# A change to a kernel

A Trainium2 kernel in raw Bass. Each change is traced through the code before it is run; then its result is given, and at the end why.

## The inputs

From the reference program:

~~~python
kernel_name = 'mk_conv_seq_d1_conv_nchw512_04e874'
_drawn_inputs = setup_inputs
def setup_inputs(seed: int = 0):
    np.random.seed(seed)
    _w = jnp.asarray
    def _rec_inputs():
        import jax
        import jax.numpy as jnp
        _gk = jax.random.key(seed)
        x = 7.22e-05 + 1 * jax.random.normal(jax.random.fold_in(_gk, 1), (16, 512, 32, 32), jnp.float32)
        return x
    x = _rec_inputs()
    def _L0_conv_setup():
        import jax, jax.numpy as jnp
        import numpy as np
        NUM_GROUPS = 32
        EPS = 1e-06
        def group_norm(x, gamma, beta):
            B, C, H, W = x.shape
            xg = x.reshape(B, NUM_GROUPS, C // NUM_GROUPS, H, W)
            mean = xg.mean(axis=(2, 3, 4), keepdims=True)
            var = xg.var(axis=(2, 3, 4), keepdims=True)
            xn = ((xg - mean) * jax.lax.rsqrt(var + EPS)).reshape(B, C, H, W)
            return xn * gamma[None, :, None, None] + beta[None, :, None, None]
        def conv1x1(x, w, b):
            return jnp.einsum('bchw,oc->bohw', x, w) + b[None, :, None, None]
        key = jax.random.key(seed)
        B, C, H, W = (16, 512, 32, 32)
        ks = jax.random.split(key, 12)
        s = 1.0 / np.sqrt(C)
        return {'x': jax.random.normal(ks[0], (B, C, H, W), dtype=jnp.float32), 'gn_gamma': jnp.ones((C,), dtype=jnp.float32), 'gn_beta': jnp.zeros((C,), dtype=jnp.float32), 'wq': jax.random.normal(ks[1], (C, C), dtype=jnp.float32) * s, 'bq': jnp.zeros((C,), dtype=jnp.float32), 'wk': jax.random.normal(ks[2], (C, C), dtype=jnp.float32) * s, 'bk': jnp.zeros((C,), dtype=jnp.float32), 'wv': jax.random.normal(ks[3], (C, C), dtype=jnp.float32) * s, 'bv': jnp.zeros((C,), dtype=jnp.float32), 'wp': jax.random.normal(ks[4], (C, C), dtype=jnp.float32) * s, 'bp': jnp.zeros((C,), dtype=jnp.float32)}
    _L0_conv_all = _L0_conv_setup()
    _L0_conv_in = {k: v for k, v in _L0_conv_all.items() if k in ('gn_gamma', 'gn_beta', 'wq', 'bq', 'wk', 'bk', 'wv', 'bv', 'wp', 'bp', )}
    del _L0_conv_all
    return {
        "x": x,
        "L0_conv_gn_gamma": _L0_conv_in["gn_gamma"],
        "L0_conv_gn_beta": _L0_conv_in["gn_beta"],
        "L0_conv_wq": _L0_conv_in["wq"],
        "L0_conv_bq": _L0_conv_in["bq"],
        "L0_conv_wk": _L0_conv_in["wk"],
        "L0_conv_bk": _L0_conv_in["bk"],
        "L0_conv_wv": _L0_conv_in["wv"],
        "L0_conv_bv": _L0_conv_in["bv"],
        "L0_conv_wp": _L0_conv_in["wp"],
        "L0_conv_bp": _L0_conv_in["bp"],
    }
def setup_inputs(seed=0):
    import zlib
    import numpy as np
    out = dict(_drawn_inputs(seed))
    spreads = {'L0_conv_gn_gamma': (1.0, 0.551),
     'L0_conv_gn_beta': (0.0, 0.1),
     'L0_conv_bq': (0.0, 0.8),
     'L0_conv_bk': (0.0, 0.8),
     'L0_conv_bv': (0.0, 0.1),
     'L0_conv_bp': (0.0, 0.1)}
    factors = {}
    for name, (base, spread) in spreads.items():
        noise = np.random.default_rng([zlib.crc32(name.encode()), seed]).standard_normal(out[name].shape)
        drawn = base * np.exp(spread * noise) if base else spread * noise
        out[name] = jnp.asarray(drawn.astype(out[name].dtype))
    for name, factor in factors.items():
        out[name] = (out[name] * factor).astype(out[name].dtype)
    return out
~~~

## The kernel

This version passes the check below. Parts that the changes do not touch are left out, as marked.

~~~python
from contextlib import ExitStack
import numpy as np
import concourse.bass as bass
from concourse import mybir
F32 = mybir.dt.float32
F32R = mybir.dt.float32r
ALU = mybir.AluOpType
ACT = mybir.ActivationFunctionType
AX = mybir.AxisListType
GAMMA, BETA, BQ, BK, BV, BP = range(6)
LEFT = {name: n for n, name in enumerate(("A11", "A12", "A22", "S1", "S2", "S3", "S4"))}
SPLIT = {name: n + 1 for n, name in enumerate(("A22", "S1", "A11", "S3", "S2", "A12", "S4"))}
RAW = {name: n + 1 for n, name in enumerate(("S1", "S3", "S2", "S4"))}
RIGHT = {name: n for n, name in enumerate(("T1", "T3", "T2", "T4"))}
def build(nc, x, wq, wk, wv, wpt, vecs, scratch, out):
    B, C, N = x.shape
    P = 128
    KC = C // P
    KH = KC // 2
    NT = N // P
    HN = N // 2
    HT = NT // 2
    GROUP = C // 32
    EPS = 1e-6
    SCALE = float(C) ** -0.5
    BN_OUT = 6
    Q = 32
    NQ = P // Q
    PAIRS = NT // 2
    GW = HN // 2
    WARM_UP = 5
    STAT_STEPS = 12
    LOWEST = -3.0e38
    def tile_of(n):
        return n // 2 + HT * (n % 2)
    def at_start(b):
        return isinstance(b, int) and b == 0
    ctx = ExitStack()
    with ctx:
        def sb(name, shape, dt=F32):
            return ctx.enter_context(nc.sbuf_tensor(name, shape, dt))
        def sem(name):
            return ctx.enter_context(nc.semaphore(name))
        x_hi = sb("x_hi", [P, KC, N], F32R)
        x_lo = sb("x_lo", [P, KC, N], F32R)
        tv_hi = sb("tv_hi", [P, NT, C], F32R)
        tv_lo = sb("tv_lo", [P, NT, C], F32R)
        g_hi = sb("g_hi", [P, KC, C], F32R)
        g_lo = sb("g_lo", [P, KC, C], F32R)
        m_hi = sb("m_hi", [P, KC, C], F32R)
        m_lo = sb("m_lo", [P, KC, C], F32R)
        with ExitStack() as early:
            w_q, w_k, w_v, w_pt = [early.enter_context(nc.sbuf_tensor(n, [P, KC, C], F32))
                                   for n in ("w_q", "w_k", "w_v", "w_pt")]
            bias_dot = early.enter_context(nc.sbuf_tensor("bias_dot", [P, 3, C], F32))
        up_hi = sb("up_hi", [P, 2, NT * HN], F32R)
        up_lo = sb("up_lo", [P, 2, NT * HN], F32R)
        x_in = sb("x_in", [P, KC, N])
        prob = sb("prob", [P, 2, N])
        blocks_in = sb("blocks_in", [P, 2, N])
        blocks_out = sb("blocks_out", [P, N])
# ... lines 62 to 66 left out
        u_bias = sb("u_bias", [P, KC])
# ... lines 68 to 72 left out
        k_const = sb("k_const", [P, 1])
# ... lines 74 to 93 left out
        row_max = sb("row_max", [P, 2])
# ... lines 95 to 97 left out
        ps = ctx.enter_context(nc.psum_tensor("ps", [P, 8, HN], F32))
# ... lines 99 to 101 left out
        s_wv, s_wpt = sem("s_wv"), sem("s_wpt")
# ... lines 103 to 110 left out
        s_const = sem("s_const")
        s_var_eps = sem("s_var_eps")
        s_rstd = sem("s_rstd")
        s_kdot = sem("s_kdot")
        s_bdot = sem("s_bdot")
        s_g, s_m = sem("s_g"), sem("s_m")
        s_u = sem("s_u")
        s_prod = {n: sem(f"s_prod{n}") for n in range(1, 8)}
        s_v = sem("s_v")
        s_vfree = sem("s_vfree")
        s_o = sem("s_o")
        s_whi = sem("s_whi")
        s_xhi = sem("s_xhi")
        s_thi = sem("s_thi")
        s_w12 = sem("s_w12")
        s_uhi = sem("s_uhi")
        s_s1, s_s12, s_s125 = sem("s_s1"), sem("s_s12"), sem("s_s125")
        s_exp = sem("s_exp")
        s_pthi = sem("s_pthi")
        s_vhi = sem("s_vhi")
        s_wlo = sem("s_wlo")
# ... lines 132 to 135 left out
        s_bias = sem("s_bias")
# ... lines 137 to 140 left out
        s_xlo = sem("s_xlo")
        s_traw = sem("s_traw")
        s_tlo = sem("s_tlo")
        s_raw = sem("s_raw")
        s_ulo = sem("s_ulo")
        s_e11, s_e22, s_e21 = sem("s_e11"), sem("s_e22"), sem("s_e21")
        s_max12 = sem("s_max12")
        s_rmax = sem("s_rmax")
# ... lines 149 to 154 left out
        s_res = sem("s_res")
        block = ctx.enter_context(nc.Block())
        def image_rows(ap, b, chunk):
            return ap[bass.ds(b, 1), chunk * P:(chunk + 1) * P, :].rearrange("a p i -> p (a i)")
# ... lines 159 to 161 left out
        def by_half(ap):
            return ap.rearrange("p (s n) -> p s n", s=2)
        def half_of(buf, n):
            return buf[:, n // 2, n % 2 * HN:(n % 2 + 1) * HN]
        def left_all(operand, name, kk):
            at = (LEFT[name] * KH + kk) * GW
            return operand[:, :, at:at + GW]
        def left_tile(operand, name, kk, p):
            at = (LEFT[name] * KH + kk) * GW + p % 2 * P
            return operand[:, p // 2, at:at + P]
        def right(xs, tvs, name, kk):
            if name in RIGHT:
                return tvs[:, RIGHT[name] * KH + kk, :]
            k, half = int(name[1]) - 1, int(name[2]) - 1
            return xs[:, KH * k + kk, half * HN:(half + 1) * HN]
        def pt_tile(operand, n):
            at = (n // 2 % 2 + 2 * (n % 2)) * P
            keys = operand[:, n // HT, :].rearrange("p (t i) -> p t i", t=NT)[:, :, at:at + P]
            return keys.rearrange("p t (q a) -> p t q a", a=Q)
        def fetched(n):
            return blocks_in[:, n % 2, :].rearrange("p (q t a) -> p t q a", q=NQ, t=NT)
# ... lines 183 to 189 left out
        def res_b(g):
            return half_of(blocks_in, g)
        def key_half(k, half):
            return x_in[:, k, half * HN:(half + 1) * HN]
        def t_raw(name, kk, first):
            n = RIGHT[name] * KH + kk
            if first:
                return half_of(blocks_in if n >= 4 else prob, n % 4)
            return key_half(*{"T1": (kk, 0), "T3": (kk, 1), "T2": (KH + kk, 1), "T4": (KH + kk, 0)}[name])
        def bank_of(p, name):
            return ps[:, p % 2 * 4 + ("E11", "E12", "E21", "E22").index(name), :]
        @block.sync
        def _(sp):
# ... lines 203 to 231 left out
            def body(b, has_next):
                if has_next:
                    sp.wait_ge(s_tlo, 8 * b + 8)
                    if at_start(b):
                        sp.wait_ge(s_dotq, 2)
                    for k in range(KC):
                        sp.dma_start(x_in[:, k, :], image_rows(x, b + 1, k)).then_inc(s_x[k], 16)
                for n in range(NT):
                    if n == NT - 1:
                        load_a(b, 0)
                        load_a(b, 1)
                    spill(b, n)
                    fetch(b, n)
                for g in range(KC):
                    load_b(b, g)
                store_a(b, 0)
                load_a(b, 2)
                store_a(b, 1)
                load_a(b, 3)
                store_a(b, 2)
                store_a(b, 3)
                for g in range(KC):
                    store_b(b, g)
            sp.dma_start(vec[:], vecs).then_inc(s_vec, 16)
            for k in range(KC):
                sp.dma_start(w_q[:, k, :], wq[k * P:(k + 1) * P, :]).then_inc(s_wq[k], 16)
            sp.dma_start(w_pt[:], wpt.rearrange("(k p) c -> p k c", p=P)).then_inc(s_wpt, 16)
            for k in range(0, KC, 2):
                sp.dma_start(x_in[:, k, :], image_rows(x, 0, k)).then_inc(s_x[k], 16)
            body(0, True)
            with nc.sync.Fori(1, B - 1) as b:
                body(b, True)
            body(B - 1, False)
            for g in range(2):
                sp.wait_ge(s_out_a[g], 16 * 2 * B)
            sp.wait_ge(s_out_b, 16 * KC * B)
        @block.gpsimd
        def _(pool):
# ... lines 270 to 285 left out
        def _(pe):
            def three(acc, left_hi, left_lo, right_hi, right_lo, start, stop, adds=False):
                nc.tensor.matmul(acc, left_hi, right_hi, start=start, stop=False, skip_group_check=adds)
                nc.tensor.matmul(acc, left_hi, right_lo, start=False, stop=False, skip_group_check=adds)
                return nc.tensor.matmul(acc, left_lo, right_hi, start=False, stop=stop, skip_group_check=adds)
            def u_turn(b, kk, i):
                if at_start(b):
                    pe.wait_ge(s_wlo, KC * kk + i + 1)
                else:
                    if kk == 0 and i == 0:
                        pe.wait_ge(s_xlo, KC * b + KC)
                    pe.wait_ge(s_res, 2 * KC * b - 2 * KC + KC * kk + i + 1)
                chunk = kk + KH * (i % 2)
                half = (1, 1, 0, 0)[i]
                cols = slice(chunk * P, (chunk + 1) * P)
                pix = slice(half * HN, (half + 1) * HN)
                for k in range(KC):
                    if at_start(b) and kk == 0 and i == 0:
                        pe.wait_ge(s_xlo, k + 1)
                    last = three(ps[:, 4 * kk + i, :], g_hi[:, k, cols], g_lo[:, k, cols], x_hi[:, k, pix],
                                 x_lo[:, k, pix], k == 0, k == KC - 1)
                last.then_inc(s_u, 1)
            def operands(b, p, left=None, rhs=None):
                if p == 0 and left:
                    pe.wait_ge(s_ulo, 14 * b + 7 + SPLIT[left])
                if p == 0 and rhs:
                    pe.wait_ge(s_tlo, 8 * b + KH * RIGHT[rhs] + KH)
# ... lines 313 to 368 left out
            def o_by_key(b, grp):
                pe.wait_ge(s_ptlo, NT * b + HT * grp + HT)
                for j in range(NT):
                    for g in range(KC):
                        last = o_step(grp, g, j)
                        if j == NT - 1:
                            last.then_inc(s_o, 1)
                    if j < NT - 1:
                        last.then_inc(s_vfree, 1)
            def body(b, has_next):
                for kk in range(KH):
                    for i in range(4):
                        u_turn(b, kk, i)
                p1(b, 0)
                p7(b, 0)
                p6(b, 0)
                p2(b, 0)
                p5(b, 0)
                for p in range(1, PAIRS):
                    p1(b, p)
                    p2(b, p)
                    p3(b, p - 1)
                    p6(b, p)
                    p4(b, p - 1)
                    p7(b, p)
                    p5(b, p)
                v_turn(b, 0)
                p3(b, PAIRS - 1)
                v_turn(b, 1)
                p4(b, PAIRS - 1)
                for j in range(2, NT):
                    v_turn(b, j)
                o_by_chunk(b, 0)
                if has_next:
                    o_by_key(b, 1)
                else:
                    o_by_chunk(b, 1)
# ... lines 406 to 418 left out
            for g in range(KC):
                for k in range(KC):
                    last = nc.tensor.matmul(ps[:, 4 + g, :], w_v[:, k, g * P:(g + 1) * P], w_pt[:, k, :],
                                            start=(k == 0), stop=(k == KC - 1))
                last.then_inc(s_m, 1)
            pe.wait_ge(s_wlo, KC)
            body(0, True)
            with nc.tensor.Fori(1, B - 1) as b:
                body(b, True)
            body(B - 1, False)
        @block.scalar
        def _(act):
            def split_left(kk, name, src, bias=None):
                if bias is None:
                    nc.scalar.activation(left_all(up_hi, name, kk), by_half(src), ACT.Copy).then_inc(s_uhi, 1)
# ... lines 434 to 436 left out
            def split_pair(b, kk):
                n = KH * b + kk
                turn = 8 * b + 4 * kk
                bias = [u_bias[:, kk + KH * i:kk + KH * i + 1] for i in range(2)]
                act.wait_ge(s_u, turn + 1)
                nc.scalar.activation(raw_of("W12", kk), ps[:, 4 * kk, :], ACT.Identity, bias=bias[0]).then_inc(s_w12, 1)
                act.wait_ge(s_u, turn + 2)
                split_left(kk, "A22", ps[:, 4 * kk + 1, :], bias[1])
                act.wait_ge(s_raw, 4 * n + RAW["S1"])
                split_left(kk, "S1", raw_of("S1", kk))
                act.wait_ge(s_u, turn + 3)
                split_left(kk, "A11", ps[:, 4 * kk + 2, :], bias[0])
                act.wait_ge(s_raw, 4 * n + RAW["S3"])
                split_left(kk, "S3", raw_of("S3", kk))
                act.wait_ge(s_raw, 4 * n + RAW["S2"])
                split_left(kk, "S2", raw_of("S2", kk))
                act.wait_ge(s_u, turn + 4)
                split_left(kk, "A12", ps[:, 4 * kk + 3, :], bias[1])
                if kk == KH - 1:
                    copy_s1(b, 0)
                act.wait_ge(s_raw, 4 * n + RAW["S4"])
                split_left(kk, "S4", raw_of("S4", kk))
# ... lines 459 to 475 left out
            def exponent(b, n):
                act.wait_ge(s_shift, NT * b + n + 1)
                if n >= 2:
                    act.wait_ge(s_blocks, NT * b + n - 1)
                at = n // 2 % 2 * 4 + n % 2 * 2
                nc.scalar.activation(prob[:, n % 2, :], ps[:, at:at + 2, :].rearrange("p a i -> p (a i)"), ACT.Exp,
                                     bias=neg_shift[:, n % 2:n % 2 + 1],
                                     accum_out=row_sum[:, n % 2:n % 2 + 1]).then_inc(s_exp, 1)
            def split_pt(b, n):
                act.wait_ge(s_fetch, 16 * (NT * b + n + 1))
                act.wait_ge(s_prod[4], PAIRS * b + 2 * (n // HT) + 2)
                nc.scalar.activation(pt_tile(up_hi, n), fetched(n), ACT.Copy).then_inc(s_pthi, 1)
            def split_v(b, j):
                act.wait_ge(s_v, NT * b + j + 1)
                nc.scalar.activation(tv_hi[:, j, :], ps[:, j, :], ACT.Copy).then_inc(s_vhi, 1)
            def split_x(b, k):
                act.wait_ge(s_y, KC * b + k + 1)
                nc.scalar.activation(x_hi[:, k, :], x_in[:, k, :], ACT.Identity,
                                     bias=vec[:, BETA, k:k + 1]).then_inc(s_xhi, 1)
            def split_t(b, name, kk, first=False):
                n = RIGHT[name] * KH + kk
                act.wait_ge(s_traw, 8 * b + n + 1)
                if not first:
                    if n < NT - 1:
                        act.wait_ge(s_vfree, (NT - 1) * b - (NT - 1) + n + 1)
                    else:
                        act.wait_ge(s_o, 2 * KC * b)
                nc.scalar.activation(tv_hi[:, n, :], t_raw(name, kk, first), ACT.Copy).then_inc(s_thi, 1)
            def body(b, has_next):
                for kk in range(KH):
                    split_pair(b, kk)
# ... lines 507 to 531 left out
                split_v(b, 7)
                split_pt(b, 7)
                if has_next:
                    for k in range(KC):
                        split_x(b + 1, k)
                    for name in RIGHT:
                        for kk in range(KH):
                            split_t(b + 1, name, kk)
            for k in range(KC):
                act.dma_start(w_k[:, k, :], wk[k * P:(k + 1) * P, :]).then_inc(s_wk[k], 16)
            for k in range(1, KC, 2):
                act.dma_start(x_in[:, k, :], image_rows(x, 0, k)).then_inc(s_x[k], 16)
            act.dma_start(w_v[:], wv.rearrange("(k p) c -> p k c", p=P)).then_inc(s_wv, 16)
            def split_weight(dst, g, scale, made, bank):
                act.wait_ge(made, g + 1)
                nc.scalar.activation(dst[:, g, :], ps[:, bank + g, :], ACT.Copy, scale=scale).then_inc(s_whi, 1)
# ... lines 548 to 551 left out
                split_x(0, k)
            for g in range(KC):
                split_weight(m_hi, g, 1.0, s_m, 4)
            for name in RIGHT:
                for kk in range(KH):
                    split_t(0, name, kk, first=True)
            act.wait_ge(s_bias, 2)
            act.wait_ge(s_bdot, 3 * KC)
            act.wait_ge(s_tlo, 8)
            body(0, True)
            with nc.scalar.Fori(1, B - 1) as b:
                body(b, True)
            body(B - 1, False)
        @block.vector
        def _(dve):
            def moments(b, k):
                dve.wait_ge(s_x[k], 16 * (b + 1))
                for n in range(2):
                    last = nc.vector.bn_stats(bn[:, k, n * BN_OUT:(n + 1) * BN_OUT], key_half(k, n))
                last.then_inc(s_bn, 1)
# ... lines 572 to 585 left out
            def group_stats(b):
                s = STAT_STEPS * b
                dve.wait_ge(s_bn, KC * b + KC)
                dve.sem_inc(s_met, 1)
                for k in range(KC):
                    last = nc.vector.bn_aggr(means[:, k, :], bn[:, k, :])
                last.then_inc(s_stat, 1)
                group_mean(s + 1, stat, mean)
                dve.wait_ge(s_stat, s + 5)
                nc.vector.tensor_tensor(dev[:], means[:, :, 0], group_means, ALU.subtract).then_inc(s_stat, 1)
                dve.wait_ge(s_stat, s + 6)
                nc.vector.tensor_tensor(sq[:], dev[:], dev[:], ALU.mult).then_inc(s_stat, 1)
                dve.wait_ge(s_stat, s + 7)
                nc.vector.tensor_tensor(ex[:, 0:KC], sq[:], means[:, :, 1], ALU.add).then_inc(s_stat, 1)
                group_mean(s + 8, ex, var)
            def centre(b):
                dve.wait_ge(s_rstd, b + 1)
                nc.vector.tensor_tensor(gain[:], rstd[:], vec[:, GAMMA, :], ALU.mult).then_inc(s_gain, 1)
                dve.wait_ge(s_gain, b + 1)
                for k in range(KC):
                    nc.vector.tensor_scalar(x_in[:, k, :], x_in[:, k, :], mean[:, 2 * k:2 * k + 1], gain[:, k:k + 1],
                                            ALU.subtract, ALU.mult).then_inc(s_y, 1)
            def split_x(b, k):
                dve.wait_ge(s_xhi, KC * b + k + 1)
                nc.vector.scalar_tensor_tensor(out=x_lo[:, k, :], in0=x_in[:, k, :], scalar=vec[:, BETA, k:k + 1],
                                               in1=x_hi[:, k, :].bitcast(F32), op0=ALU.add,
                                               op1=ALU.subtract).then_inc(s_xlo, 1)
            def raw_t(b, kk, name, first=False):
                dst = t_raw(name, kk, first)
                t1, t2 = t_raw("T1", kk, first), t_raw("T2", kk, first)
                beta = vec[:, BETA, KH + kk:KH + kk + 1]
                if name == "T1":
                    nc.vector.tensor_tensor(dst, key_half(kk, 1), key_half(kk, 0), ALU.subtract).then_inc(s_traw, 1)
                    return
                dve.wait_ge(s_traw, 8 * b + {"T3": 1, "T2": 3, "T4": 5}[name] + kk)
                src, scalar, other = {"T3": (key_half(KH + kk, 1), beta_step[:, kk:kk + 1], key_half(kk, 1)),
                                      "T2": (key_half(KH + kk, 1), beta, t1),
                                      "T4": (key_half(KH + kk, 0), beta, t2)}[name]
                nc.vector.scalar_tensor_tensor(out=dst, in0=src, scalar=scalar, in1=other, op0=ALU.add,
                                               op1=ALU.subtract).then_inc(s_traw, 1)
            def split_t(b, name, kk, first=False):
                n = RIGHT[name] * KH + kk
                dve.wait_ge(s_thi, 8 * b + n + 1)
                nc.vector.tensor_tensor(tv_lo[:, n, :], t_raw(name, kk, first), tv_hi[:, n, :].bitcast(F32),
                                        ALU.subtract).then_inc(s_tlo, 1)
            def column_sums(n, src, width, dst):
                nc.vector.tensor_reduce(dot_q[:, 0:width], src.rearrange("p (c r) -> p c r", r=Q), AX.X, ALU.add,
                                        apply_transpose=True).then_inc(s_dotq, 1)
                dve.wait_ge(s_dotq, n + 1)
                for q in range(NQ):
                    last = nc.vector.tensor_copy(dot_4[0:Q, q, 0:width], dot_q[q * Q:(q + 1) * Q, 0:width])
                last.then_inc(s_dot4, 1)
                dve.wait_ge(s_dot4, n + 1)
                nc.vector.tensor_reduce(dot_s[0:Q, 0:width], dot_4[0:Q, :, 0:width].rearrange("p q c -> p c q"), AX.X,
                                        ALU.add).then_inc(s_dots, 1)
                dve.wait_ge(s_dots, n + 1)
                for a in range(NQ):
                    last = nc.vector.tensor_copy(dst[a * Q:(a + 1) * Q, :], dot_s[0:Q, 0:width].rearrange(
                        "p (m a) -> p m a", a=NQ)[:, :, a])
                last.then_inc(s_dot, 1)
# ... lines 646 to 655 left out
            def split_pair(b, kk):
                n = KH * b + kk
                bias = [u_bias[:, kk + KH * i:kk + KH * i + 1] for i in range(2)]
                w22, w11, w21 = [ps[:, 4 * kk + i, :] for i in range(1, 4)]
                if kk == 1 and not at_start(b):
                    dve.wait_ge(s_out_b, 16 * KC * b)
                dve.wait_ge(s_w12, n + 1)
                dve.wait_ge(s_uhi, 7 * n + SPLIT["A22"])
                raw_left("S1", kk, w22, bias[1], "W12", ALU.add, False)
                split_left(kk, "A22", w22, bias[1])
                dve.wait_ge(s_uhi, 7 * n + SPLIT["S1"])
                split_left(kk, "S1", raw_of("S1", kk))
                dve.wait_ge(s_uhi, 7 * n + SPLIT["A11"])
                raw_left("S3", kk, w11, bias[0], "W12", ALU.subtract, False)
                split_left(kk, "A11", w11, bias[0])
                raw_left("S2", kk, w11, bias[0], "S1", ALU.subtract, True)
                dve.wait_ge(s_uhi, 7 * n + SPLIT["S3"])
                split_left(kk, "S3", raw_of("S3", kk))
                dve.wait_ge(s_uhi, 7 * n + SPLIT["S2"])
                split_left(kk, "S2", raw_of("S2", kk))
                dve.wait_ge(s_uhi, 7 * n + SPLIT["A12"])
                split_left(kk, "A12", w21, bias[1])
                raw_left("S4", kk, w21, bias[1], "S2", ALU.subtract, False)
                dve.wait_ge(s_uhi, 7 * n + SPLIT["S4"])
                split_left(kk, "S4", raw_of("S4", kk))
# ... lines 681 to 710 left out
            def shift(n):
                t, at = tile_of(n), n % 2
                nc.vector.scalar_tensor_tensor(out=neg_shift[:, at:at + 1], in0=row_max[:, at:at + 1],
                                               scalar=t_bias[:, t:t + 1], in1=t_bias[:, t:t + 1], op0=ALU.add,
                                               op1=ALU.subtract, reverse1=True).then_inc(s_shift, 1)
# ... lines 716 to 721 left out
            def transpose_blocks(b, n):
                if not (at_start(b) and n == 0):
                    dve.wait_ge(s_spill, 16 * NQ * (NT * b + n))
                dve.wait_ge(s_scaled, NT * b + n + 1)
                nc.vector.transpose(blocks_out[:].rearrange("p (q t a) -> p t q a", q=NQ, t=NT),
                                    prob[:, n % 2, :].rearrange("p (t q a) -> p t q a", q=NQ, a=Q)
                                    ).then_inc(s_blocks, 1)
            def split_pt(b, n):
                dve.wait_ge(s_pthi, NT * b + n + 1)
                nc.vector.tensor_tensor(pt_tile(up_lo, n), fetched(n), pt_tile(up_hi, n).bitcast(F32),
                                        ALU.subtract).then_inc(s_ptlo, 1)
            def split_v(b, j):
                dve.wait_ge(s_vhi, NT * b + j + 1)
                nc.vector.tensor_tensor(tv_lo[:, j, :], ps[:, j, :], tv_hi[:, j, :].bitcast(F32),
                                        ALU.subtract).then_inc(s_vlo, 1)
            def result(b, grp, g):
                dve.wait_ge(s_o, 2 * KC * b + KC * grp + g + 1)
                if grp == 0:
                    dve.wait_ge(s_res_a[g % 2], 16 * (2 * b + g // 2 + 1))
                    rows = res[:, g % 2, :]
                else:
                    dve.wait_ge(s_res_b[g], 16 * (b + 1))
                    rows = res_b(g)
                acc = ps[:, KC * grp + g, :]
                nc.vector.scalar_tensor_tensor(out=rows, in0=acc, scalar=o_bias[:, g:g + 1], in1=rows, op0=ALU.add,
                                               op1=ALU.add).then_inc(s_res, 1)
            def bias_product(which, weight, arrived, column, k, before):
                dve.wait_ge(arrived, 16)
                if k == 0:
                    nc.vector.tensor_scalar(bias_dot[:, which, :], weight[:, 0, :], vec[:, column, 0:1], None,
                                            ALU.mult).then_inc(s_bdot, 1)
                else:
                    dve.wait_ge(s_bdot, before)
                    nc.vector.scalar_tensor_tensor(out=bias_dot[:, which, :], in0=weight[:, k, :],
                                                   scalar=vec[:, column, k:k + 1], in1=bias_dot[:, which, :],
                                                   op0=ALU.mult, op1=ALU.add).then_inc(s_bdot, 1)
            def add_kdot(b, k, dst):
                if k == 0:
                    nc.vector.tensor_scalar(dst, x_in[:, 0, :], k_row[:, 0:1], k_const[:],
                                            ALU.mult, ALU.add).then_inc(s_kdot, 1)
                else:
                    dve.wait_ge(s_kdot, KC * b + k)
                    nc.vector.scalar_tensor_tensor(out=dst, in0=x_in[:, k, :], scalar=k_row[:, k:k + 1], in1=dst,
                                                   op0=ALU.mult, op1=ALU.add).then_inc(s_kdot, 1)
            def image_sums(b, kdot):
                dve.wait_ge(s_kdot, KC * b + KC)
                column_sums(b + 1, kdot, N // Q, t_bias)
            def body(b, has_next):
                for kk in range(KH):
                    split_pair(b, kk)
                if at_start(b):
                    for k in range(KC):
                        add_kdot(0, k, x_in[:, 0, :])
                    image_sums(0, x_in[:, 0, :])
                e11(b, 0)
                for p in range(1, PAIRS):
                    e22(b, p - 1)
# ... lines 779 to 818 left out
                split_pt(b, 7)
                if has_next:
                    group_stats(b + 1)
                result(b, 0, 0)
                if has_next:
                    centre(b + 1)
                result(b, 0, 1)
                if has_next:
                    for k in range(KC):
                        split_x(b + 1, k)
                result(b, 0, 2)
                if has_next:
                    for k in range(KC):
                        add_kdot(b + 1, k, blocks_out[:])
                result(b, 0, 3)
                if has_next:
                    image_sums(b + 1, blocks_out[:])
                    for name in RIGHT:
                        for kk in range(KH):
                            raw_t(b + 1, kk, name)
                    for name in ("T1", "T3", "T2"):
                        for kk in range(KH):
                            split_t(b + 1, name, kk)
                result(b, 1, 0)
                result(b, 1, 1)
                if has_next:
                    for kk in range(KH):
                        split_t(b + 1, "T4", kk)
                result(b, 1, 2)
                result(b, 1, 3)
            def split_weight(dst_hi, dst_lo, g, scale, n, bank):
                dve.wait_ge(s_whi, n + 1)
                nc.vector.scalar_tensor_tensor(out=dst_lo[:, g, :], in0=ps[:, bank + g, :], scalar=scale,
                                               in1=dst_hi[:, g, :].bitcast(F32), op0=ALU.mult,
                                               op1=ALU.subtract).then_inc(s_wlo, 1)
            dve.wait_ge(s_vec, 16)
            for k in range(KC):
                bias_product(0, w_k, s_wk[k], BQ, k, 2 * k - 1)
                bias_product(1, w_q, s_wq[k], BK, k, 2 * k)
            for k in range(KC):
                bias_product(2, w_pt, s_wpt, BV, k, 2 * KC + k)
            dve.wait_ge(s_bdot, 3 * KC)
            column_sums(0, bias_dot[:].rearrange("p w c -> p (w c)"), 3 * C // Q,
# ... lines 862 to 870 left out
            nc.vector.tensor_tensor(k_tmp[:, 1, :], k_row[:], vec[:, BETA, :], ALU.mult).then_inc(s_bias, 1)
            dve.wait_ge(s_bias, 6)
            nc.vector.tensor_reduce(k_sum[:], k_tmp[:], AX.X, ALU.add).then_inc(s_bias, 1)
            dve.wait_ge(s_bias, 7)
            nc.vector.scalar_tensor_tensor(out=k_const[:], in0=k_sum[:, 0:1], scalar=SCALE, in1=k_sum[:, 1:2],
                                           op0=ALU.mult, op1=ALU.add).then_inc(s_bias, 1)
            for k in range(KC):
                moments(0, k)
            dve.wait_ge(s_const, 5)
            group_stats(0)
            for g in range(2):
                split_weight(g_hi, g_lo, g, SCALE, g, 0)
            centre(0)
            for g in range(2, KC):
                split_weight(g_hi, g_lo, g, SCALE, g, 0)
            for k in range(KC):
                split_x(0, k)
            for g in range(KC):
                split_weight(m_hi, m_lo, g, 1.0, KC + g, 4)
            for name in RIGHT:
                for kk in range(KH):
                    raw_t(0, kk, name, first=True)
            for name in RIGHT:
                for kk in range(KH):
                    split_t(0, name, kk, first=True)
            body(0, True)
            with nc.vector.Fori(1, B - 1) as b:
                body(b, True)
            body(B - 1, False)
def kernel(**inputs):
# ... lines 901 to 915 left out
    args = [nc.dram_tensor(n, a.shape, mybir.dt.from_np(a.dtype), kind="ExternalInput").ap() for n, a in arrays.items()]
    out = nc.dram_tensor("out", (b, c, h * w), F32, kind="ExternalOutput").ap()
    scratch = nc.dram_tensor("scratch", (h * w // 128, 4, 32, 4, h * w // 4), F32, kind="Internal").ap()
    build(nc, *args, scratch, out)
    result = run_bass_kernel_spmd(nc, [arrays], core_ids=[0])
    return result.results[0]["out"].reshape(b, c, h, w)
~~~

## The check

Each version is built for the chip and then run in the instruction-level simulator with its race detector on. The run must end, and the outputs must be finite and agree with the reference within bounds. A version can fail by a data race, a semaphore race, a deadlock, NaN or inf, wrong values, a read of memory that it has not written, or a refusal by the build. The simulator fills memory that was never written with NaN and refuses most reads of bytes that still belong to an earlier tile.

## Change 1, to the kernel above

~~~diff
--- before.py
+++ after.py
@@ -114,6 +114,9 @@
         s_kdot = sem("s_kdot")
         s_bdot = sem("s_bdot")
         s_g, s_m = sem("s_g"), sem("s_m")
+        s_u0, s_e0 = sem("s_u0"), sem("s_e0")
+        s_u0hi, s_u0lo = sem("s_u0hi"), sem("s_u0lo")
+        s_max0 = sem("s_max0")
         s_u = sem("s_u")
         s_prod = {n: sem(f"s_prod{n}") for n in range(1, 8)}
         s_v = sem("s_v")
@@ -169,6 +172,15 @@
         def left_tile(operand, name, kk, p):
             at = (LEFT[name] * KH + kk) * GW + p % 2 * P
             return operand[:, p // 2, at:at + P]
+        def first_all(operand, chunk, half):
+            at = (KC * half + chunk) * GW
+            return operand[:, :, at:at + GW]
+        def first_tile(operand, chunk, n):
+            at = (KC * (n % 2) + chunk) * GW + n // 2 % 2 * P
+            return operand[:, n // 2 // 2, at:at + P]
+        def first_banks(n):
+            at = n // 2 % 2 * 4 + n % 2 * 2
+            return ps[:, at:at + 2, :].rearrange("p a i -> p (a i)")
         def right(xs, tvs, name, kk):
             if name in RIGHT:
                 return tvs[:, RIGHT[name] * KH + kk, :]
@@ -191,10 +203,7 @@
             return half_of(blocks_in, g)
         def key_half(k, half):
             return x_in[:, k, half * HN:(half + 1) * HN]
-        def t_raw(name, kk, first):
-            n = RIGHT[name] * KH + kk
-            if first:
-                return half_of(blocks_in if n >= 4 else prob, n % 4)
+        def t_raw(name, kk):
             return key_half(*{"T1": (kk, 0), "T3": (kk, 1), "T2": (KH + kk, 1), "T4": (KH + kk, 0)}[name])
         def bank_of(p, name):
             return ps[:, p % 2 * 4 + ("E11", "E12", "E21", "E22").index(name), :]
@@ -255,9 +264,9 @@
             sp.dma_start(vec[:], vecs).then_inc(s_vec, 16)
             for k in range(KC):
                 sp.dma_start(w_q[:, k, :], wq[k * P:(k + 1) * P, :]).then_inc(s_wq[k], 16)
-            sp.dma_start(w_pt[:], wpt.rearrange("(k p) c -> p k c", p=P)).then_inc(s_wpt, 16)
             for k in range(0, KC, 2):
                 sp.dma_start(x_in[:, k, :], image_rows(x, 0, k)).then_inc(s_x[k], 16)
+            sp.dma_start(w_pt[:], wpt.rearrange("(k p) c -> p k c", p=P)).then_inc(s_wpt, 16)
             body(0, True)
             with nc.sync.Fori(1, B - 1) as b:
                 body(b, True)
@@ -289,19 +298,14 @@
                 nc.tensor.matmul(acc, left_hi, right_lo, start=False, stop=False, skip_group_check=adds)
                 return nc.tensor.matmul(acc, left_lo, right_hi, start=False, stop=stop, skip_group_check=adds)
             def u_turn(b, kk, i):
-                if at_start(b):
-                    pe.wait_ge(s_wlo, KC * kk + i + 1)
-                else:
-                    if kk == 0 and i == 0:
-                        pe.wait_ge(s_xlo, KC * b + KC)
-                    pe.wait_ge(s_res, 2 * KC * b - 2 * KC + KC * kk + i + 1)
+                if kk == 0 and i == 0:
+                    pe.wait_ge(s_xlo, KC * b + KC)
+                pe.wait_ge(s_res, 2 * KC * b - 2 * KC + KC * kk + i + 1)
                 chunk = kk + KH * (i % 2)
                 half = (1, 1, 0, 0)[i]
                 cols = slice(chunk * P, (chunk + 1) * P)
                 pix = slice(half * HN, (half + 1) * HN)
                 for k in range(KC):
-                    if at_start(b) and kk == 0 and i == 0:
-                        pe.wait_ge(s_xlo, k + 1)
                     last = three(ps[:, 4 * kk + i, :], g_hi[:, k, cols], g_lo[:, k, cols], x_hi[:, k, pix],
                                  x_lo[:, k, pix], k == 0, k == KC - 1)
                 last.then_inc(s_u, 1)
@@ -375,6 +379,40 @@
                             last.then_inc(s_o, 1)
                     if j < NT - 1:
                         last.then_inc(s_vfree, 1)
+            def first_u(half, chunk):
+                pe.wait_ge(s_wlo, KC * half + chunk + 1)
+                cols = slice(chunk * P, (chunk + 1) * P)
+                pix = slice(half * HN, (half + 1) * HN)
+                for k in range(KC):
+                    if half == 0 and chunk == 0:
+                        pe.wait_ge(s_xlo, k + 1)
+                    last = three(ps[:, KC * half + chunk, :], g_hi[:, k, cols], g_lo[:, k, cols], x_hi[:, k, pix],
+                                 x_lo[:, k, pix], k == 0, k == KC - 1)
+                last.then_inc(s_u0, 1)
+            def first_scores(n):
+                if n < 4:
+                    pe.wait_ge(s_u0lo, KC * (n % 2) + KC)
+                else:
+                    pe.wait_ge(s_exp, n - 3)
+                for half in range(2):
+                    keys = slice(half * HN, (half + 1) * HN)
+                    for c in range(KC):
+                        last = three(ps[:, n // 2 % 2 * 4 + n % 2 * 2 + half, :], first_tile(up_hi, c, n),
+                                     first_tile(up_lo, c, n), x_hi[:, c, keys], x_lo[:, c, keys], c == 0, c == KC - 1)
+                last.then_inc(s_e0, 1)
+            def first():
+                for half in range(2):
+                    for chunk in range(KC):
+                        first_u(half, chunk)
+                for n in range(NT):
+                    first_scores(n)
+                for j in range(NT):
+                    v_turn(0, j)
+                o_by_chunk(0, 0)
+                o_by_key(0, 1)
+                pe.sem_inc(s_u, 8)
+                for n in s_prod:
+                    pe.sem_inc(s_prod[n], PAIRS)
             def body(b, has_next):
                 for kk in range(KH):
                     for i in range(4):
@@ -422,7 +460,7 @@
                                             start=(k == 0), stop=(k == KC - 1))
                 last.then_inc(s_m, 1)
             pe.wait_ge(s_wlo, KC)
-            body(0, True)
+            first()
             with nc.tensor.Fori(1, B - 1) as b:
                 body(b, True)
             body(B - 1, False)
@@ -483,7 +521,10 @@
                                      accum_out=row_sum[:, n % 2:n % 2 + 1]).then_inc(s_exp, 1)
             def split_pt(b, n):
                 act.wait_ge(s_fetch, 16 * (NT * b + n + 1))
-                act.wait_ge(s_prod[4], PAIRS * b + 2 * (n // HT) + 2)
+                if at_start(b):
+                    act.wait_ge(s_e0, HT * (n // HT) + HT)
+                else:
+                    act.wait_ge(s_prod[4], PAIRS * b + 2 * (n // HT) + 2)
                 nc.scalar.activation(pt_tile(up_hi, n), fetched(n), ACT.Copy).then_inc(s_pthi, 1)
             def split_v(b, j):
                 act.wait_ge(s_v, NT * b + j + 1)
@@ -492,15 +533,49 @@
                 act.wait_ge(s_y, KC * b + k + 1)
                 nc.scalar.activation(x_hi[:, k, :], x_in[:, k, :], ACT.Identity,
                                      bias=vec[:, BETA, k:k + 1]).then_inc(s_xhi, 1)
-            def split_t(b, name, kk, first=False):
+            def split_t(b, name, kk):
                 n = RIGHT[name] * KH + kk
                 act.wait_ge(s_traw, 8 * b + n + 1)
-                if not first:
-                    if n < NT - 1:
-                        act.wait_ge(s_vfree, (NT - 1) * b - (NT - 1) + n + 1)
-                    else:
-                        act.wait_ge(s_o, 2 * KC * b)
-                nc.scalar.activation(tv_hi[:, n, :], t_raw(name, kk, first), ACT.Copy).then_inc(s_thi, 1)
+                if n < NT - 1:
+                    act.wait_ge(s_vfree, (NT - 1) * b - (NT - 1) + n + 1)
+                else:
+                    act.wait_ge(s_o, 2 * KC * b)
+                nc.scalar.activation(tv_hi[:, n, :], t_raw(name, kk), ACT.Copy).then_inc(s_thi, 1)
+            def next_image(b):
+                for k in range(KC):
+                    split_x(b, k)
+                for name in RIGHT:
+                    for kk in range(KH):
+                        split_t(b, name, kk)
+            def first():
+                for half in range(2):
+                    for chunk in range(KC):
+                        act.wait_ge(s_u0, KC * half + chunk + 1)
+                        nc.scalar.activation(first_all(up_hi, chunk, half), by_half(ps[:, KC * half + chunk, :]),
+                                             ACT.Identity, bias=u_bias[:, chunk:chunk + 1]).then_inc(s_u0hi, 1)
+                for n in range(4):
+                    exponent(0, n)
+                split_pt(0, 0)
+                split_pt(0, 1)
+                exponent(0, 4)
+                split_pt(0, 2)
+                exponent(0, 5)
+                split_pt(0, 3)
+                exponent(0, 6)
+                split_v(0, 0)
+                split_pt(0, 4)
+                exponent(0, 7)
+                split_v(0, 1)
+                split_v(0, 2)
+                split_pt(0, 5)
+                split_v(0, 3)
+                split_v(0, 4)
+                split_pt(0, 6)
+                split_v(0, 5)
+                split_v(0, 6)
+                split_v(0, 7)
+                split_pt(0, 7)
+                next_image(1)
             def body(b, has_next):
                 for kk in range(KH):
                     split_pair(b, kk)
@@ -532,11 +607,7 @@
                 split_v(b, 7)
                 split_pt(b, 7)
                 if has_next:
-                    for k in range(KC):
-                        split_x(b + 1, k)
-                    for name in RIGHT:
-                        for kk in range(KH):
-                            split_t(b + 1, name, kk)
+                    next_image(b + 1)
             for k in range(KC):
                 act.dma_start(w_k[:, k, :], wk[k * P:(k + 1) * P, :]).then_inc(s_wk[k], 16)
             for k in range(1, KC, 2):
@@ -552,13 +623,14 @@
                 split_x(0, k)
             for g in range(KC):
                 split_weight(m_hi, g, 1.0, s_m, 4)
-            for name in RIGHT:
-                for kk in range(KH):
-                    split_t(0, name, kk, first=True)
             act.wait_ge(s_bias, 2)
             act.wait_ge(s_bdot, 3 * KC)
-            act.wait_ge(s_tlo, 8)
-            body(0, True)
+            act.sem_inc(s_thi, 8)
+            act.sem_inc(s_w12, KH)
+            act.sem_inc(s_uhi, 14)
+            for copied in (s_s1, s_s12, s_s125):
+                act.sem_inc(copied, PAIRS)
+            first()
             with nc.scalar.Fori(1, B - 1) as b:
                 body(b, True)
             body(B - 1, False)
@@ -610,9 +682,9 @@
                 nc.vector.scalar_tensor_tensor(out=x_lo[:, k, :], in0=x_in[:, k, :], scalar=vec[:, BETA, k:k + 1],
                                                in1=x_hi[:, k, :].bitcast(F32), op0=ALU.add,
                                                op1=ALU.subtract).then_inc(s_xlo, 1)
-            def raw_t(b, kk, name, first=False):
-                dst = t_raw(name, kk, first)
-                t1, t2 = t_raw("T1", kk, first), t_raw("T2", kk, first)
+            def raw_t(b, kk, name):
+                dst = t_raw(name, kk)
+                t1, t2 = t_raw("T1", kk), t_raw("T2", kk)
                 beta = vec[:, BETA, KH + kk:KH + kk + 1]
                 if name == "T1":
                     nc.vector.tensor_tensor(dst, key_half(kk, 1), key_half(kk, 0), ALU.subtract).then_inc(s_traw, 1)
@@ -623,10 +695,10 @@
                                       "T4": (key_half(KH + kk, 0), beta, t2)}[name]
                 nc.vector.scalar_tensor_tensor(out=dst, in0=src, scalar=scalar, in1=other, op0=ALU.add,
                                                op1=ALU.subtract).then_inc(s_traw, 1)
-            def split_t(b, name, kk, first=False):
+            def split_t(b, name, kk):
                 n = RIGHT[name] * KH + kk
                 dve.wait_ge(s_thi, 8 * b + n + 1)
-                nc.vector.tensor_tensor(tv_lo[:, n, :], t_raw(name, kk, first), tv_hi[:, n, :].bitcast(F32),
+                nc.vector.tensor_tensor(tv_lo[:, n, :], t_raw(name, kk), tv_hi[:, n, :].bitcast(F32),
                                         ALU.subtract).then_inc(s_tlo, 1)
             def column_sums(n, src, width, dst):
                 nc.vector.tensor_reduce(dot_q[:, 0:width], src.rearrange("p (c r) -> p c r", r=Q), AX.X, ALU.add,
@@ -766,13 +838,86 @@
             def image_sums(b, kdot):
                 dve.wait_ge(s_kdot, KC * b + KC)
                 column_sums(b + 1, kdot, N // Q, t_bias)
+            def finish(b, has_next):
+                result(b, 0, 0)
+                if has_next:
+                    centre(b + 1)
+                result(b, 0, 1)
+                if has_next:
+                    for k in range(KC):
+                        split_x(b + 1, k)
+                result(b, 0, 2)
+                if has_next:
+                    for k in range(KC):
+                        add_kdot(b + 1, k, blocks_out[:])
+                result(b, 0, 3)
+                if has_next:
+                    image_sums(b + 1, blocks_out[:])
+                    for name in RIGHT:
+                        for kk in range(KH):
+                            raw_t(b + 1, kk, name)
+                    for name in ("T1", "T3", "T2"):
+                        for kk in range(KH):
+                            split_t(b + 1, name, kk)
+                result(b, 1, 0)
+                result(b, 1, 1)
+                if has_next:
+                    for kk in range(KH):
+                        split_t(b + 1, "T4", kk)
+                result(b, 1, 2)
+                result(b, 1, 3)
+            def first_u(half, chunk):
+                turn = KC * half + chunk
+                dve.wait_ge(s_u0hi, turn + 1)
+                nc.vector.scalar_tensor_tensor(out=first_all(up_lo, chunk, half), in0=by_half(ps[:, turn, :]),
+                                               scalar=u_bias[:, chunk:chunk + 1],
+                                               in1=first_all(up_hi, chunk, half).bitcast(F32), op0=ALU.add,
+                                               op1=ALU.subtract).then_inc(s_u0lo, 1)
+            def first_max(n):
+                dve.wait_ge(s_e0, n + 1)
+                nc.vector.tensor_reduce(row_max[:, n % 2:n % 2 + 1], first_banks(n), AX.X, ALU.max).then_inc(s_max0, 1)
+                dve.wait_ge(s_max0, n + 1)
+                shift(n)
+            def first():
+                for k in range(KC):
+                    add_kdot(0, k, x_in[:, 0, :])
+                for chunk in range(KC):
+                    first_u(0, chunk)
+                image_sums(0, x_in[:, 0, :])
+                for chunk in range(KC):
+                    first_u(1, chunk)
+                for n in range(NT):
+                    first_max(n)
+                    if n >= 1:
+                        transpose_blocks(0, n - 1)
+                    if n == 5:
+                        split_pt(0, 0)
+                        split_pt(0, 1)
+                    if n > 5:
+                        split_pt(0, n - 4)
+                    inverse(0, n)
+                split_v(0, 0)
+                transpose_blocks(0, 7)
+                split_v(0, 1)
+                split_pt(0, 4)
+                split_v(0, 2)
+                moments(1, 0)
+                split_v(0, 3)
+                split_pt(0, 5)
+                moments(1, 1)
+                split_v(0, 4)
+                split_v(0, 5)
+                split_pt(0, 6)
+                split_v(0, 6)
+                split_v(0, 7)
+                split_pt(0, 7)
+                moments(1, 2)
+                moments(1, 3)
+                group_stats(1)
+                finish(0, True)
             def body(b, has_next):
                 for kk in range(KH):
                     split_pair(b, kk)
-                if at_start(b):
-                    for k in range(KC):
-                        add_kdot(0, k, x_in[:, 0, :])
-                    image_sums(0, x_in[:, 0, :])
                 e11(b, 0)
                 for p in range(1, PAIRS):
                     e22(b, p - 1)
@@ -819,33 +964,7 @@
                 split_pt(b, 7)
                 if has_next:
                     group_stats(b + 1)
-                result(b, 0, 0)
-                if has_next:
-                    centre(b + 1)
-                result(b, 0, 1)
-                if has_next:
-                    for k in range(KC):
-                        split_x(b + 1, k)
-                result(b, 0, 2)
-                if has_next:
-                    for k in range(KC):
-                        add_kdot(b + 1, k, blocks_out[:])
-                result(b, 0, 3)
-                if has_next:
-                    image_sums(b + 1, blocks_out[:])
-                    for name in RIGHT:
-                        for kk in range(KH):
-                            raw_t(b + 1, kk, name)
-                    for name in ("T1", "T3", "T2"):
-                        for kk in range(KH):
-                            split_t(b + 1, name, kk)
-                result(b, 1, 0)
-                result(b, 1, 1)
-                if has_next:
-                    for kk in range(KH):
-                        split_t(b + 1, "T4", kk)
-                result(b, 1, 2)
-                result(b, 1, 3)
+                finish(b, has_next)
             def split_weight(dst_hi, dst_lo, g, scale, n, bank):
                 dve.wait_ge(s_whi, n + 1)
                 nc.vector.scalar_tensor_tensor(out=dst_lo[:, g, :], in0=ps[:, bank + g, :], scalar=scale,
@@ -855,6 +974,17 @@
             for k in range(KC):
                 bias_product(0, w_k, s_wk[k], BQ, k, 2 * k - 1)
                 bias_product(1, w_q, s_wq[k], BK, k, 2 * k)
+            for k in range(KC):
+                moments(0, k)
+            dve.wait_ge(s_const, 5)
+            group_stats(0)
+            for g in range(2):
+                split_weight(g_hi, g_lo, g, SCALE, g, 0)
+            centre(0)
+            for g in range(2, KC):
+                split_weight(g_hi, g_lo, g, SCALE, g, 0)
+            for k in range(KC):
+                split_x(0, k)
             for k in range(KC):
                 bias_product(2, w_pt, s_wpt, BV, k, 2 * KC + k)
             dve.wait_ge(s_bdot, 3 * KC)
@@ -874,26 +1004,15 @@
             dve.wait_ge(s_bias, 7)
             nc.vector.scalar_tensor_tensor(out=k_const[:], in0=k_sum[:, 0:1], scalar=SCALE, in1=k_sum[:, 1:2],
                                            op0=ALU.mult, op1=ALU.add).then_inc(s_bias, 1)
-            for k in range(KC):
-                moments(0, k)
-            dve.wait_ge(s_const, 5)
-            group_stats(0)
-            for g in range(2):
-                split_weight(g_hi, g_lo, g, SCALE, g, 0)
-            centre(0)
-            for g in range(2, KC):
-                split_weight(g_hi, g_lo, g, SCALE, g, 0)
-            for k in range(KC):
-                split_x(0, k)
             for g in range(KC):
                 split_weight(m_hi, m_lo, g, 1.0, KC + g, 4)
-            for name in RIGHT:
-                for kk in range(KH):
-                    raw_t(0, kk, name, first=True)
-            for name in RIGHT:
-                for kk in range(KH):
-                    split_t(0, name, kk, first=True)
-            body(0, True)
+            dve.sem_inc(s_traw, 8)
+            dve.sem_inc(s_tlo, 8)
+            dve.sem_inc(s_raw, 8)
+            dve.sem_inc(s_ulo, 14)
+            for made in (s_e11, s_e22, s_e21, s_max12, s_rmax):
+                dve.sem_inc(made, PAIRS)
+            first()
             with nc.vector.Fori(1, B - 1) as b:
                 body(b, True)
             body(B - 1, False)
~~~

### Trace

1. The diff, in order.
- New semaphores `s_u0`, `s_e0`, `s_u0hi`, `s_u0lo`, `s_max0`.
- New views `first_all` and `first_tile` over `up_hi`/`up_lo`, and `first_banks` over `ps`.
- `t_raw` loses its first-image buffers.
- SP loads `w_pt` after its `x_in` chunks.
- PE: `u_turn` loses its start waits. `first_u`, `first_scores` and `first` replace `body(0, True)`, and `s_u` and `s_prod` are topped up.
- ACT: `split_pt` waits on `s_e0` for image 0. `first` and `next_image` are added. `s_thi`, `s_w12`, `s_uhi`, `s_s1`, `s_s12` and `s_s125` are topped up.
- DVE: `finish` is factored out, and `first_u`, `first_max` and `first` are added. Statistics, the g splits and x splits move ahead of `bias_product(2, ...)`. Nine semaphores are topped up.

2. Space and operands. No buffer is added. `first_all` ends at (4+3)*256+256 = 2048 elements, and a row of `up_hi` holds NT*HN = 8*512 = 4096. `first_tile` for n=7 starts at (4+3)*256+128 and takes 128, in half 7//4 = 1. `by_half(ps[:, turn, :])` gives [128, 2, 256], matching `first_all`. Queries of tile n: half `n % 2`, side `n // 4`, offset `n // 2 % 2 * 128`. That gives pixel tile n//2 + 4*(n%2), which is `tile_of(n)`. The indices close.

3. Do the u results lose their banks too early? Half 0 lies in banks 0-3, half 1 in banks 4-7. `first_u(1, 0)` waits `s_wlo` 5, so bank 4's m split is done. `first_scores(0)` writes banks 0,1 after `s_u0lo` 4. n=1 writes 2,3 after 8, n=2 writes 4,5 and n=3 writes 6,7, both after that. n=4 returns to banks 0,1 after `s_exp` 1, and n=7 to 6,7 after `s_exp` 4. The exponent follows `shift(n)`, which follows the maximum. `pe.wait_ge(s_exp, n - 3)` closes the banks.

4. Are the top-ups consistent? Image 1 on ACT waits `s_u` 9, and 8 came from `pe.sem_inc(s_u, 8)`. DVE waits `s_uhi` 14+1 and `s_thi` 9, after top-ups of 14 and 8. `s_prod[4]` for b=1 waits 4+2, after 4. The early `s_tlo` 8 lets SP past its first wait, but SP also waits `s_dotq` 2. That comes from the reduction in `image_sums(0, ...)`, after every DVE read of image 0's `x_in`. ACT's reads were ordered by `s_xhi` before `split_x` on DVE. This closes.

5. Is `k_const` ordered before `add_kdot(0, 0, ...)`? Its writer raises `s_bias` to 8. Four `split_weight` operations follow, waiting only on `s_whi`, and then the read. No printed wait covers it. The Trainium skill's Vector engine page says one intervening DVE operation removes the stale same-engine read, and four intervene. How strictly the detector treats such a pair is not visible. The old order had `group_stats(0)` with its own `s_stat` waits in between. This stays a possible fault.

6. `t_bias` in `shift(0)`: `image_sums` writes it, and then `dve.wait_ge(s_max0, n + 1)` waits on a later DVE instruction. VectorE's queue is strict FIFO, so the sums are complete. Closed.

7. Transposes against the spill round trip. The DVE loop reads `first_max(n)`, then `transpose_blocks(0, n - 1)` if n >= 1, then at n=5 `split_pt(0, 0)` and `split_pt(0, 1)`, and beyond that `split_pt(0, n - 4)`. By trip:
- n=1: T0. n=2: T1. n=3: T2. n=4: T3.
- n=5: T4, then pt0 and pt1.
- n=6: T5, then pt2. n=7: T6, then pt3.

`transpose_blocks(0, n)` waits `s_spill >= 16 * NQ * n`. T4 therefore needs 16*4*4 = 256, meaning spills 0 to 3 have landed.

8. Can spill 3 be issued by then? SP runs `spill(b, n)` then `fetch(b, n)` in one instruction stream: spill0, fetch0, spill1, fetch1, spill2, fetch2, spill3. The bodies of `spill` and `fetch` are left out. Their destination is fixed by `fetched(n)`, which is `blocks_in[:, n % 2, :]`, so fetch2 reuses slot 0, the slot of fetch0. Slot 0 is read by ACT's `split_pt(0, 0)` and by DVE's `split_pt(0, 0)`, whose tensor_tensor takes `fetched(n)` as input and increments `s_ptlo`. Fetch2 must await that DVE read, or else overwrite unread bytes.

9. Could `fetch` lag by a block so that the point disappears? Eight calls cover eight blocks, and `spill(b, 7)` comes directly before the last call, so block 7 is fetched by call 7. ACT's `split_pt` waits `s_fetch` 16*(n+1), one fetch of 16 per block. Fetch2 belongs to call 2, ahead of spill3.

10. Following the cycle:
- DVE at n=5 sits in T4, waiting for spill3.
- Spill3 is behind fetch2 on SP.
- Fetch2 waits for DVE's pt0.
- pt0 is behind T4 in the DVE stream.

Can another engine break it? ACT has run exponents 0-3 and pt0 and pt1 (fetches 0 and 1 landed, `s_e0` is 4), and then exponent 4, since `s_shift` 5 and `s_blocks` 3 are met. ACT's pt2 then waits for fetch2. PE scores proceed on `s_exp`. None of them increments `s_spill` or `s_ptlo`. The cycle stands.

11. Is it only that one place? T5 needs spill4, behind fetch3, which needs pt1. T6 needs pt2 and T7 needs pt3. In each case `split_pt` precedes the transpose. T3 needs only spill2, which precedes fetch2. The rule is pt(k-4) before T(k), and only T4 breaks it. The old interleaving in `body` is left out, so no comparison is possible.

12. Remaining places. `exponent(0, n)` for n >= 2 waits `s_blocks` n-1, met by T0 to T3 for n up to 5. `pt_tile(up_hi, 0..3)` overwrites side 0 only, and `s_e0` 4 covers its readers. `split_v` from `ps` banks rests on `v_turn`, left out. Where `root` for image 1 runs is left out too.

13. Weighing. The T4/fetch2 cycle holds on every schedule, provided `fetch` guards its two-slot buffer. If it did not, the same lines would make a race on `blocks_in`. The `k_const` pair is met earlier but is only possible, since four operations intervene. The forecast is a hang during the first image.

Verdict before the run: it deadlocks (chance of passing: 8 in 100).

### Result

The version failed with a data race.

~~~text
RaceCondition: Single-core race (core 0)
READ(k_const) without proper synchronization with prior op WRITE(k_const) which is DVE instruction #66, but this READ is only synchronized with DVE instructions through #65.
Prior Instruction I-3121 : DVE TensorScalarPtr wait:S[s_bias]>=7 out=[dt.float32@k_const_set:[[1, 128], [1, 1]]] in=[dt.float32@k_sum_set:[[2, 128], [1, 1]], 0.04419417382415922, dt.float32@k_sum_set+1:[[2, 128], [1, 1]]] op0=AluOpType.mult reverse0=False op1=AluOpType.add reverse1=False apply_transpose=False is_tensor_scalar_addr=False is_scalar_tensor_tensor=True is_tensor_tensor_scan=False negate_second_output=False  update:S[s_bias]++1
Current Instruction I-3139 : DVE TensorScalarPtr out=[dt.float32@x_in_set:[[4096, 128], [1, 1024]]] in=[dt.float32@x_in_set:[[4096, 128], [1, 1024]], dt.float32@k_row_set:[[4, 128], [1, 1]], dt.float32@k_const_set:[[1, 128], [1, 1]]] op0=AluOpType.mult reverse0=False op1=AluOpType.add reverse1=False apply_transpose=False is_tensor_scalar_addr=False is_scalar_tensor_tensor=False is_tensor_tensor_scan=False negate_second_output=False  update:S[s_kdot]++1
~~~

## Trying a fix

Step 5: the `k_const` write, I-3121, is DVE instruction #66; the first `add_kdot`, I-3139, is synchronized only through #65. `first` must wait for that write's eighth `s_bias` increment. Also mended: the likely cycle of step 10, by putting `split_pt` before the transpose.

~~~diff
--- before.py
+++ after.py
@@ -880,4 +880,5 @@
                 shift(n)
             def first():
+                dve.wait_ge(s_bias, 8)
                 for k in range(KC):
                     add_kdot(0, k, x_in[:, 0, :])
@@ -889,6 +890,4 @@
                 for n in range(NT):
                     first_max(n)
-                    if n >= 1:
-                        transpose_blocks(0, n - 1)
                     if n == 5:
                         split_pt(0, 0)
@@ -896,4 +895,6 @@
                     if n > 5:
                         split_pt(0, n - 4)
+                    if n >= 1:
+                        transpose_blocks(0, n - 1)
                     inverse(0, n)
                 split_v(0, 0)
~~~

The `k_const` write waits for `s_bias` 7 and raises it to 8, so the new wait orders the read and can end. With `split_pt(0, 0)` ahead of T4, fetch2 and then spill3 can proceed; ACT reaches its first two `split_pt` calls before exponent 4, without T4. Later trips keep the same order. The left-out bodies of `v_turn`, `inverse`, `spill` and `fetch` may still hide a fault, which leaves some doubt. Chance of passing: 77 in 100.

The patched version passed the check.

The run confirms the patched version in the simulator; it was not run on a chip. `dve.wait_ge(s_bias, 8)` is in force, so the race is cured, not hushed. The second hunk rests on the left-out `fetch`, and no run tested it alone. It also moves T5 and T6 behind the `split_pt` calls of their trips; by step 11 the swap was needed for T4 alone.

## Why change 1 failed

A DVE read of what DVE wrote needs a wait on that write's completion or on a later DVE compute instruction's, or an explicit drain between them; program order is not enough for the checker. The wait may also reach the write through another engine: DVE's `split_x` reads what `centre` wrote after a wait on `s_xhi`, which ACT raises after its own wait on `s_y`. The rule for waits comes from the message and from these printed waits.

In the passing kernel the write stood before `group_stats(0)`, whose `s_stat` waits are met by later DVE instructions and so covered it.

By the Vector engine page's measurement in step 5, a chip is likely unharmed (not run on a chip).

The trace in hindsight. Step 5 found the pair but left it open with "How strictly the detector treats such a pair is not visible", and step 13 ranked it "only possible". Intervening operations were taken as perhaps enough for the checker. The printed kernel pointed the other way: dependent DVE operations carry waits on their own semaphores, such as `dve.wait_ge(s_kdot, KC * b + k)`. Step 6 itself needed a later DVE completion to close `t_bias`, which step 5's pair lacks. The read also precedes the suspected hang, so it should have ranked first.

The T4/fetch2 cycle of steps 7 to 11 is likely but was not shown by a run, since the race ended the first one. The patched version does not have it: at n=5 `split_pt(0, 0)` now precedes `transpose_blocks(0, 4)`, and every later pt(k-4) still precedes T(k).

To carry over. When setup code is reordered on one engine, look for reads that relied on waits inside the moved block. A DVE write and a later DVE read of it need between them an explicit drain, or a wait on that write or on a later DVE compute instruction, directly or through another engine that waited for it, and unrelated operations between them do not satisfy the race detector.
